# A change to a kernel

A Trainium2 kernel in Tile for eight cores. Each change is traced through the code before it is run; then its result is given, and at the end why.

## The inputs

From the reference program:

~~~python
kernel_name = 'mk_recurrent_d1_jaxref_r8_bebc3c'
~~~

The reference program's inputs, by name, type and shape, before any split over the cores:

~~~text
L0_attn_x: bfloat16 [16, 512, 128]
L0_attn_norm_gamma: bfloat16 [128]
L0_attn_norm_beta: bfloat16 [128]
L0_attn_in_w: bfloat16 [128, 512]
L0_attn_in_b: bfloat16 [512]
L0_attn_dw_w: bfloat16 [256, 7]
L0_attn_dw_b: bfloat16 [256]
L0_attn_log_decay: bfloat16 [256]
L0_attn_mix_w: bfloat16 [256, 256]
L0_attn_mix_b: bfloat16 [256]
L0_attn_out_w: bfloat16 [256, 128]
L0_attn_out_b: bfloat16 [128]
L0_ffn_Wr: bfloat16 [128, 8]
L0_ffn_Wg: bfloat16 [8, 128, 512]
L0_ffn_Wu: bfloat16 [8, 128, 512]
L0_ffn_Wd: bfloat16 [8, 512, 128]
~~~

## The kernel

This version passes the check below. Lines that stand in the diff are not repeated here, as marked.

~~~python
# ... lines 1 to 3 stand in the diff
from concourse.masks import make_identity, make_upper_triangular
F32 = mybir.dt.float32
BF = mybir.dt.bfloat16
I32 = mybir.dt.int32
ACT = mybir.ActivationFunctionType
OP = mybir.AluOpType
AX = mybir.AxisListType
ET = mybir.EngineType
NE, HID, T, KC = 8, 512, 512, 7
CAP = 104
EPS = 1e-5
DSCALE = float(1.0 / (12.0 ** 0.5))
def input_shard_spec():
    return {"L0_attn_x": (("core_a", "core_b", "hbm"), None, None)}
def kernel(tc, ins, outs):
    groups = [list(range(8))]
    with (
        tc.sbuf_pool(name="const", bufs=1) as cp,
        tc.sbuf_pool(name="work", bufs=3) as kp,
        tc.psum_pool(name="ps", bufs=1) as pp,
    ):
        recv = cp.tile([128, 16, 512], BF, name="recv")
        with tc.collective(replica_groups=groups, sems=3, shared_outs=[recv[:]]) as cc:
            Kern(tc, ins, outs[0], cc, recv, cp, kp, pp).run()
class Kern:
    def __init__(self, tc, ins, out, cc, recv, cp, kp, pp):
        self.tc, self.nc, self.ins, self.out = tc, tc.nc, ins, out
        self.cc, self.recv, self.cp, self.kp, self.pp = cc, recv, cp, kp, pp
    def t(self, shape, dt, name):
        return self.cp.tile(shape, dt, name=name)
    def mm(self):
        return self.pp.tile([128, 512], F32, name="mm", tag="mm", bufs=4)
# ... lines 36 to 46 stand in the diff
        self.X = t([128, 8, 128], BF, "X")
        for s in range(2):
            (D if s == 0 else S).dma_start(out=self.X[:, 4 * s : 4 * s + 4, :], in_=ins["L0_attn_x"][s].rearrange("(p n) c -> p n c", n=4))
        def vec(nm, k, eng):
            v = t([128, k], BF, "v_" + nm)
            eng.dma_start(out=v[:], in_=ins["L0_attn_" + nm][:].rearrange("(k p) -> p k", p=128))
            return v
        self.inw = t([128, 512], BF, "inw")
        D.dma_start(out=self.inw[:], in_=ins["L0_attn_in_w"][:, :])
        self.wr = t([128, NE], BF, "wr")
# ... lines 57 to 69 stand in the diff
        self.oub = t([128, 128], BF, "oub")
        D.dma_start(out=self.oub[:], in_=ins["L0_attn_out_b"][:].partition_broadcast(128))
        self.wg, self.wu, self.wd = [], [], []
        for e in range(NE):
            a, b, d = t([128, HID], BF, f"wg{e}"), t([128, HID], BF, f"wu{e}"), t([128, 4, 128], BF, f"wd{e}")
            D.dma_start(out=a[:], in_=ins["L0_ffn_Wg"][e])
            D.dma_start(out=b[:], in_=ins["L0_ffn_Wu"][e])
            D.dma_start(out=d[:], in_=ins["L0_ffn_Wd"][e].rearrange("(p k) c -> p k c", k=4))
            self.wg.append(a)
            self.wu.append(b)
            self.wd.append(d)
# ... lines 81 to 326 stand in the diff
        pt = self.trp()
        for i in range(k):
            P.transpose(pt[0:CAP, i, :], self.Gw[:, n0 + i, e, :], self.ident[:])
        V.tensor_copy(self.GT[:, e, n0:n1, :], pt[0:CAP, 0:k, :])
    def experts(self, n0, n1):
        nc, kp = self.nc, self.kp
# ... lines 333 to 340 stand in the diff
                for j in range(2):
                    n = n0 + 2 * g + j
                    P.matmul(px[:, g * CAP : g * CAP + CAP], self.xn1[:, n, :], self.G[:, n, :, e], start=(j == 0), stop=(j == 1))
            xg = kp.tile([128, 2 * CAP], BF, name="xg")
            S.copy(xg[:, 0:W], px[:, 0:W])
            return xg
        def up(e, xg):
            h = kp.tile([128, 4, 2 * CAP], BF, name="h")
            nk = 2 if ng == 2 else 4
            for kk in range(4 // nk):
                pg, pu = self.mm(), self.mm()
                for ps, w in ((pg, self.wg[e]), (pu, self.wu[e])):
                    for j in range(nk):
                        P.matmul(ps[:, j * W : j * W + W], w[:, nk * kk + j : HID : 4], xg[:, 0:W], start=True, stop=True)
                sl = kp.tile([128, 4 * CAP], BF, name="sl")
                S.activation(sl[:, 0 : nk * W], pg[:, 0 : nk * W], ACT.Silu)
                V.tensor_tensor(h[:, nk * kk : nk * kk + nk, 0:W], pu[:, 0 : nk * W].rearrange("p (j w) -> p j w", j=nk),
                                sl[:, 0 : nk * W].rearrange("p (j w) -> p j w", j=nk), OP.mult)
            return h
        def down(e, h):
            pe = self.sm()
            for g in range(ng):
                for k in range(4):
                    P.matmul(pe[0:CAP, g * 128 : g * 128 + 128], h[:, k, g * CAP : g * CAP + CAP], self.wd[e][:, k, :], start=(k == 0), stop=(k == 3))
            eo = kp.tile([CAP, 2, 128], BF, name="eo")
# ... lines 366 to 371 stand in the diff
                    P.matmul(acc[:, i * 128 : i * 128 + 128], self.GT[:, e, n0 + i, :], eo[:, g, :], start=False, stop=(e == NE - 1 and i == n1 - n0 - 1))
        xg = gather(0)
        pd = ps = None
        for e in range(NE):
# ... lines 376 to 383 stand in the diff
            if pd is not None:
# ... lines 385 to 393 stand in the diff
        o = self.t([128, k, 128], BF, f"o{n0}")
        V.tensor_tensor(o[:], self.sr[:, n0:n1, :], sg[:, 0:k, :], OP.mult)
        V.tensor_tensor(o[:], o[:], self.X[:, n0:n1, :], OP.add)
        self.o = o
        yield
    def send(self, o, n0, n1, idx, last):
        tc, nc, cc, recv, out = self.tc, self.nc, self.cc, self.recv, self.out
        s, a, b = n0 // 4, n0 % 4, (n1 - 1) % 4 + 1
        eng = [ET.Pool, ET.SP] + ([ET.Activation] if last else [])
        for arm in tc.SwitchCoreId(eng):
            me = arm.logical % 8
            base = arm.logical - me
            phys0 = logical_to_physical_core_id(base, arm.node_id_4)
            if me:
                p0 = PhysicalAddress.from_phys(phys0 % 128, node_id=arm.node_id_4)
                cc.remote_dma(
                    recv[:, 2 * me + s, a * 128 : b * 128],
                    o[:].rearrange("p n c -> p (n c)"),
                    remote_sem=cc.sems[idx],
                    pid=p0.pnc,
                    routing_id=p0.rid,
                    dma_engine_mask=get_dma_mask_from_physical(int(arm) % 128, phys0 % 128),
                )
            else:
                ov = out[:, :, :].rearrange("q (p n) c -> p q n c", n=4)
                nc.sync.dma_start(out=ov[:, s, a:b, :], in_=o[:])
                if idx == 0:
                    cc.wait_entry_barrier(synchronizes=[recv[:]])
                inc = 0
                for r in range(1, 8):
                    pr = logical_to_physical_core_id(base + r, arm.node_id_4) % 128
                    inc += bin(get_dma_mask_from_physical(pr, phys0 % 128)).count("1")
                cc.wait_inc(cc.sems[idx], inc, acquire=[recv[:]])
                for r in range(1, 8):
                    (nc.scalar if last and r % 2 == 0 else nc.sync).dma_start(
                        out=ov[:, 2 * r + s, a:b, :], in_=recv[:, 2 * r + s, a * 128 : b * 128].rearrange("p (n c) -> p n c", c=128))
    def warm(self, n):
        ps = self.mm()
# ... lines 432 to 468 stand in the diff
~~~

## The check

Each version is built for the chip and then run in the instruction-level simulator with its race detector on. The run must end, and the outputs must be finite and agree with the reference within bounds. A version can fail by a data race, a semaphore race, a deadlock, NaN or inf, wrong values, a read of memory that it has not written, or a refusal by the build. The simulator fills memory that was never written with NaN and refuses most reads of bytes that still belong to an earlier tile. Tile gives a tile its slot at its first write; tiles of one tag take their slots in the order in which the code first writes them, while other ready work may be reordered; a deadlock over slots is found when the kernel is built. The race detector takes semaphore waits and drains, with what follows from them, as order. Queue order serves between TensorE's matmuls and transposes, except in the row-tile case below; on another engine it does not order a compute instruction's write after an earlier compute instruction's read, whatever the distance. It also counts as data races, when nothing orders them, two engines on one PSUM bank and 32-partition quadrant, reads included; two matmuls from different row tiles of one tiling mode into one bank and quadrant; and two Pool instructions in which different Q7 cores both read or both write the same 16 partitions, the cores being counted from each operand's start partition. A wait on an engine's compute instruction covers its earlier compute instructions. Most reads of SBUF or PSUM bytes last written under another tensor's name are refused, padding included.

## Change 1, to the kernel above

~~~diff
--- before.py
+++ after.py
@@ -1,3 +1,4 @@
+import concourse.bass as bass
 import concourse.tile as tile
 from concourse import mybir
 from concourse.libnrt import get_dma_mask_from_physical, logical_to_physical_core_id, PhysicalAddress
@@ -36,11 +37,9 @@
     def sm(self):
         return self.pp.tile([128, 512], F32, name="sm", tag="sm", bufs=2)
     def trp(self):
-        if not hasattr(self, "trb"):
-            self.trb = self.pp.tile([128, 2, 4, 128], BF, name="trb", tag="tr", bufs=1)
-            self.tri = 0
-        self.tri ^= 1
-        return self.trb[:, self.tri]
+        return self.pp.tile([128, 4, 128], BF, name="trp", tag="tr", bufs=1)
+    def mmt(self):
+        return self.pp.tile([128, 4, 128], BF, name="mmt", tag="mm", bufs=4)
     def load(self):
         nc, ins, t = self.nc, self.ins, self.t
         S, D = nc.scalar, nc.sync
@@ -57,13 +56,13 @@
         S.dma_start(out=self.wr[:], in_=ins["L0_ffn_Wr"][:, :])
         self.gam = vec("norm_gamma", 1, D)
         self.bet = vec("norm_beta", 1, D)
+        self.inb = vec("in_b", 4, D)
         self.dww = t([128, 2, KC], BF, "dww")
-        S.dma_start(out=self.dww[:], in_=ins["L0_attn_dw_w"][:, :].rearrange("(m p) k -> p m k", p=128))
-        self.inb = vec("in_b", 4, D)
-        self.ldc = vec("log_decay", 2, S)
+        D.dma_start(out=self.dww[:], in_=ins["L0_attn_dw_w"][:, :].rearrange("(m p) k -> p m k", p=128))
+        self.ldc = vec("log_decay", 2, D)
         self.mxw = t([128, 2, 256], BF, "mxw")
         D.dma_start(out=self.mxw[:], in_=ins["L0_attn_mix_w"][:, :].rearrange("(m p) k -> p m k", p=128))
-        self.dwb = vec("dw_b", 2, S)
+        self.dwb = vec("dw_b", 2, D)
         self.mxb = vec("mix_b", 2, D)
         self.ouw = t([128, 2, 128], BF, "ouw")
         D.dma_start(out=self.ouw[:], in_=ins["L0_attn_out_w"][:, :].rearrange("(m p) k -> p m k", p=128))
@@ -81,246 +80,268 @@
     def consts(self):
         nc, t = self.nc, self.t
         G, V, S = nc.gpsimd, nc.vector, nc.scalar
-        warm = t([128, 1], F32, "warm")
-        V.memset(warm[:], 0.0)
-        S.activation(warm[:], warm[:], ACT.Silu)
         self.zer = t([128, 512], BF, "zer")
         V.memset(self.zer[:], 0.0)
+        wm = t([128, 1], F32, "wm")
+        V.memset(wm[:], 0.0)
+        S.activation(wm[:], wm[:], ACT.Silu)
+        self.ones = t([128, 128], BF, "ones")
+        V.memset(self.ones[:], 1.0)
         self.ident = t([128, 128], BF, "ident")
         make_identity(nc, self.ident[:])
         self.tie = t([128, NE], F32, "tie")
         G.iota(self.tie[:], [[-1, NE]], base=NE, channel_multiplier=0, allow_small_or_imprecise_dtypes=True)
         self.ltri = t([128, 128], BF, "ltri")
         make_upper_triangular(nc, self.ltri[:], 1.0, diag=False)
-        self.ones = t([128, 128], BF, "ones")
-        V.memset(self.ones[:], 1.0)
         self.iota = t([128, CAP, NE], BF, "iota")
         G.iota(self.iota[:], [[1, CAP], [0, NE]], base=1, channel_multiplier=0, allow_small_or_imprecise_dtypes=True)
         self.accD = t([128, 8, 128], BF, "accD")
-        G.memset(self.accD[:], 0.0)
-    def prep(self):
-        nc, t = self.nc, self.t
-        G, V, S, P = nc.gpsimd, nc.vector, nc.scalar, nc.tensor
-        self.inws = t([128, 512], BF, "inws")
-        V.tensor_scalar(self.inws[:], self.inw[:], self.gam[:, 0:1], None, OP.mult)
-        ps = self.sm()
-        for j in range(4):
-            P.matmul(ps[:, j : j + 1], self.inw[:, j * 128 : (j + 1) * 128], self.bet[:, 0:1], start=True, stop=True)
-        self.ub = t([128, 4], F32, "ub")
-        V.tensor_tensor(self.ub[:], ps[:, 0:4], self.inb[:], OP.add)
-        self.ubh = t([128, 2], F32, "ubh")
-        V.tensor_scalar(self.ubh[:], self.ub[:, 0:2], 0.5, None, OP.mult)
-        th = t([128, 2], F32, "thd")
-        S.activation(th[:], self.ldc[:], ACT.Tanh, scale=0.5)
-        self.dec = t([128, 2], F32, "dec")
-        V.tensor_scalar(self.dec[:], th[:], 0.5, 0.5, OP.mult, OP.add)
-    def prep2(self):
-        nc, t = self.nc, self.t
-        G, V, S, P = nc.gpsimd, nc.vector, nc.scalar, nc.tensor
-        dwf = t([128, 2, KC], F32, "dwf")
-        V.tensor_copy(dwf[:], self.dww[:])
-        self.diag = t([128, 2, KC, 128], BF, "diag")
-        for m in range(2):
-            for k in range(KC):
-                (G if m else V).tensor_scalar(self.diag[:, m, k, :], self.ident[:], dwf[:, m, k : k + 1], None, OP.mult)
-        self.cbias = t([128, 2], F32, "cbias")
-        V.tensor_tensor(self.cbias[:], self.dwb[:], self.mxb[:], OP.add)
-        self.ouwh = t([128, 2, 128], BF, "ouwh")
-        G.tensor_scalar(self.ouwh[:], self.ouw[:], 0.5, None, OP.mult)
-    def ln_tiles(self):
-        t = self.t
         self.st = t([128, 8, 6], F32, "st")
         self.mv = t([128, 8, 2], F32, "mv")
         self.rr = t([128, 2, 8], F32, "rr")
         self.nmr = t([128, 8], F32, "nmr")
         self.xn1 = t([128, 8, 128], BF, "xn1")
         self.xn2 = t([128, 8, 128], BF, "xn2")
-    def ln(self, s):
-        nc, t = self.nc, self.t
-        G, V, S, P = nc.gpsimd, nc.vector, nc.scalar, nc.tensor
+        self.xT = t([128, 8, 128], BF, "xT")
+        self.sr = t([128, 8, 128], BF, "sr")
+        self.xo = t([128, 8, 128], BF, "xo")
+        self.G = t([128, 8, CAP, NE], BF, "G")
+        self.Gw = t([128, 8, NE, CAP], BF, "Gw")
+        self.GT = t([CAP, NE, 8, 128], BF, "GT")
+        self.vb = [t([128, 2, T + 8], BF, f"vb{s}") for s in range(2)]
+        for s in range(2):
+            V.memset(self.vb[s][:, :, 0:8], 0.0)
+        self.diag = t([128, 2, KC, 128], BF, "diag")
+        self.dwf = t([128, 2, KC], F32, "dwf")
+        self.dec = t([128, 2], F32, "dec")
+        self.thd = t([128, 2], F32, "thd")
+        self.cbias = t([128, 2], F32, "cbias")
+        self.inws = t([128, 512], BF, "inws")
+        self.ub = t([128, 4], F32, "ub")
+        self.ubh = t([128, 2], F32, "ubh")
+        self.cs = t([128, NE], F32, "cs")
+        self.ouwh = t([128, 2, 128], BF, "ouwh")
+    def mix(self, a, b):
+        for i in range(max(len(a), len(b))):
+            if i < len(a):
+                a[i]()
+            if i < len(b):
+                b[i]()
+    def stats(self, s):
+        V = self.nc.vector
+        r = range(4 * s, 4 * s + 4)
+        return [lambda n=n: V.bn_stats(self.st[:, n, :], self.X[:, n, :]) for n in r] + [
+            lambda n=n: V.bn_aggr(self.mv[:, n, :], self.st[:, n, :]) for n in r]
+    def rstd(self, s):
+        V, t = self.nc.vector, self.t
         a = slice(4 * s, 4 * s + 4)
-        for n in range(4 * s, 4 * s + 4):
-            V.bn_stats(self.st[:, n, :], self.X[:, n, :])
-        for n in range(4 * s, 4 * s + 4):
-            V.bn_aggr(self.mv[:, n, :], self.st[:, n, :])
         var = self.mv[:, a, 1]
-        ve = t([128, 2, 4], F32, f"ve{s}")
-        V.tensor_scalar(ve[:, 0, :], var, EPS, None, OP.add)
-        V.scalar_tensor_tensor(ve[:, 1, :], ve[:, 0, :], EPS, var, OP.mult, OP.add)
-        y = t([128, 2, 4], F32, f"ynr{s}")
-        w = t([128, 2, 4], F32, f"wnr{s}")
-        V.tensor_scalar(y[:].bitcast(I32), ve[:].bitcast(I32), -0.5, 1596981241.0, OP.mult, OP.add)
+        ve, y, w = (t([128, 2, 4], F32, f"{k}{s}") for k in ("ve", "ynr", "wnr"))
+        L = [
+            lambda: V.tensor_scalar(ve[:, 0, :], var, EPS, None, OP.add),
+            lambda: V.scalar_tensor_tensor(ve[:, 1, :], ve[:, 0, :], EPS, var, OP.mult, OP.add),
+            lambda: V.tensor_scalar(y[:].bitcast(I32), ve[:].bitcast(I32), -0.5, 1596981241.0, OP.mult, OP.add),
+        ]
         for it, (ca, cb) in enumerate(((-0.703952253, 1.681914091), (-0.5, 1.5))):
-            V.scalar_tensor_tensor(w[:], y[:], ca, y[:], OP.mult, OP.mult)
-            V.tensor_tensor(w[:], w[:], ve[:], OP.mult)
-            V.scalar_tensor_tensor(self.rr[:, :, a] if it == 1 else y[:], w[:], cb, y[:], OP.add, OP.mult)
-        for n in range(4 * s, 4 * s + 4):
-            V.tensor_scalar(self.xn2[:, n, :], self.X[:, n, :], self.mv[:, n, 0:1], self.rr[:, 1, n : n + 1], OP.subtract, OP.mult)
-    def ln1(self, s):
+            o = self.rr[:, :, a] if it == 1 else y[:]
+            L += [
+                lambda ca=ca: V.scalar_tensor_tensor(w[:], y[:], ca, y[:], OP.mult, OP.mult),
+                lambda: V.tensor_tensor(w[:], w[:], ve[:], OP.mult),
+                lambda cb=cb, o=o: V.scalar_tensor_tensor(o, w[:], cb, y[:], OP.add, OP.mult),
+            ]
+        return L
+    def norm2(self, s):
+        V = self.nc.vector
+        return [lambda n=n: V.tensor_scalar(self.xn2[:, n, :], self.X[:, n, :], self.mv[:, n, 0:1], self.rr[:, 1, n : n + 1], OP.subtract, OP.mult)
+                for n in range(4 * s, 4 * s + 4)]
+    def norm1(self, s):
         V, S = self.nc.vector, self.nc.scalar
         a = slice(4 * s, 4 * s + 4)
         V.scalar_tensor_tensor(self.nmr[:, a], self.mv[:, a, 0], -1.0, self.rr[:, 0, a], OP.mult, OP.mult)
         for n in range(4 * s, 4 * s + 4):
             S.activation(self.xn1[:, n, :], self.X[:, n, :], ACT.Identity, bias=self.nmr[:, n : n + 1], scale=self.rr[:, 0, n : n + 1])
-    def raw_t(self):
-        nc, t = self.nc, self.t
-        S, P = nc.scalar, nc.tensor
-        self.xT = t([128, 8, 128], BF, "xT")
-        for s in range(2):
-            px = self.trp()
-            for n in range(4):
-                P.transpose(px[:, n, :], self.X[:, 4 * s + n, :], self.ident[:])
-            S.copy(self.xT[:, 4 * s : 4 * s + 4, :], px[:])
-    def router(self):
-        nc, t = self.nc, self.t
-        G, V, S, P = nc.gpsimd, nc.vector, nc.scalar, nc.tensor
-        pcs = self.sm()
-        P.matmul(pcs[:, 0:NE], self.ones[:], self.wr[:], start=True, stop=True)
-        cs = t([128, NE], F32, "cs")
-        V.tensor_copy(cs[:], pcs[:, 0:NE])
+        self.nc.gpsimd.tensor_tensor(self.xo[:, a, :], self.xn1[:, a, :], self.oub[:].unsqueeze(1).to_broadcast([128, 4, 128]), OP.add)
+    def raw_t(self, s):
+        S, P = self.nc.scalar, self.nc.tensor
+        px = self.mmt()
+        for n in range(4):
+            P.transpose(px[:, n, :], self.X[:, 4 * s + n, :], self.ident[:])
+        S.copy(self.xT[:, 4 * s : 4 * s + 4, :], px[:])
+    def prep(self):
+        V, S, P = self.nc.vector, self.nc.scalar, self.nc.tensor
+        ps = self.sm()
+        for j in range(4):
+            P.matmul(ps[:, j : j + 1], self.inw[:, j * 128 : (j + 1) * 128], self.bet[:, 0:1], start=True, stop=True)
+        P.matmul(ps[:, 8 : 8 + NE], self.ones[:], self.wr[:], start=True, stop=True)
+        S.activation(self.thd[:], self.ldc[:], ACT.Tanh, scale=0.5)
+        L = [
+            lambda: V.tensor_tensor(self.ub[:], ps[:, 0:4], self.inb[:], OP.add),
+            lambda: V.tensor_copy(self.cs[:], ps[:, 8 : 8 + NE]),
+            lambda: V.tensor_scalar(self.ubh[:], self.ub[:, 0:2], 0.5, None, OP.mult),
+            lambda: V.tensor_copy(self.dwf[:], self.dww[:]),
+            lambda: V.tensor_scalar(self.dec[:], self.thd[:], 0.5, 0.5, OP.mult, OP.add),
+        ]
+        return L
+    def diags(self, m, eng):
+        return [lambda k=k: eng.tensor_scalar(self.diag[:, m, k, :], self.ident[:], self.dwf[:, m, k : k + 1], None, OP.mult) for k in range(KC)]
+    def logits(self):
+        P = self.nc.tensor
         plg = self.sm()
         for n in range(8):
             P.matmul(plg[:, n * NE : n * NE + NE], self.xT[:, n, :], self.wr[:], start=True, stop=True)
+        self.plg = plg
+    def route1(self):
+        V, t = self.nc.vector, self.t
         sh = [128, 8, NE]
-        lg = t(sh, F32, "lg")
-        V.tensor_tensor(lg[:], self.mv[:, :, 0].unsqueeze(2).to_broadcast(sh), cs[:].unsqueeze(1).to_broadcast(sh), OP.mult)
-        V.tensor_tensor(lg[:], plg[:, 0 : 8 * NE].rearrange("p (n e) -> p n e", e=NE), lg[:], OP.subtract)
+        self.sh = sh
+        lg, lg2 = t(sh, F32, "lg"), t(sh, F32, "lg2")
         tb = self.tie[:].unsqueeze(1).to_broadcast(sh)
+        L = [
+            lambda: V.tensor_tensor(lg[:], self.mv[:, :, 0].unsqueeze(2).to_broadcast(sh), self.cs[:].unsqueeze(1).to_broadcast(sh), OP.mult),
+            lambda: V.tensor_tensor(lg[:], self.plg[:, 0 : 8 * NE].rearrange("p (n e) -> p n e", e=NE), lg[:], OP.subtract),
+        ]
         def first_max(src, sfx):
-            m = t([128, 8], F32, f"m{sfx}")
-            V.tensor_reduce(m[:], src, AX.X, OP.max)
-            eq = t(sh, F32, f"eq{sfx}")
-            V.tensor_tensor(eq[:], src, m[:].unsqueeze(2).to_broadcast(sh), OP.is_equal)
-            V.tensor_tensor(eq[:], eq[:], tb, OP.mult)
-            q = t([128, 8], F32, f"q{sfx}")
-            V.tensor_reduce(q[:], eq[:], AX.X, OP.max)
-            oh = t(sh, F32, f"oh{sfx}")
-            V.tensor_tensor(oh[:], tb, q[:].unsqueeze(2).to_broadcast(sh), OP.is_equal)
-            return m, oh
-        m1, o1 = first_max(lg[:], "a")
-        lg2 = t(sh, F32, "lg2")
-        V.scalar_tensor_tensor(lg2[:], o1[:], -3.0e38, lg[:], OP.mult, OP.add)
-        m2, o2 = first_max(lg2[:], "b")
-        A = t(sh, BF, "A")
-        V.tensor_tensor(A[:], o1[:], o2[:], OP.add)
-        pos = self.sm()
+            m, q = t([128, 8], F32, f"m{sfx}"), t([128, 8], F32, f"q{sfx}")
+            eq, oh = t(sh, F32, f"eq{sfx}"), t(sh, F32, f"oh{sfx}")
+            return m, oh, [
+                lambda: V.tensor_reduce(m[:], src, AX.X, OP.max),
+                lambda: V.tensor_tensor(eq[:], src, m[:].unsqueeze(2).to_broadcast(sh), OP.is_equal),
+                lambda: V.tensor_tensor(eq[:], eq[:], tb, OP.mult),
+                lambda: V.tensor_reduce(q[:], eq[:], AX.X, OP.max),
+                lambda: V.tensor_tensor(oh[:], tb, q[:].unsqueeze(2).to_broadcast(sh), OP.is_equal),
+            ]
+        self.m1, self.o1, la = first_max(lg[:], "a")
+        self.m2, self.o2, lb = first_max(lg2[:], "b")
+        self.A = t(sh, BF, "A")
+        L += la + [lambda: V.scalar_tensor_tensor(lg2[:], self.o1[:], -3.0e38, lg[:], OP.mult, OP.add)] + lb
+        L += [lambda: V.tensor_tensor(self.A[:], self.o1[:], self.o2[:], OP.add)]
+        return L
+    def place(self):
+        V, P, t = self.nc.vector, self.nc.tensor, self.t
+        A = self.A
+        pos, cnt = self.sm(), self.sm()
         posv = pos[:, 0:64].rearrange("p (n e) -> p n e", e=NE)
         P.matmul(pos[:, 0:64], self.ltri[:], A[:].rearrange("p n e -> p (n e)"), start=True, stop=False)
         P.matmul(posv[:, 1::2, :], self.ones[:], A[:, 0::2, :], start=False, stop=True)
-        cnt = self.sm()
         cntv = cnt[:, 0:32].rearrange("p (n e) -> p n e", e=NE)
         P.matmul(cntv, self.ones[:], A[:, 0::2, :], start=True, stop=False)
         P.matmul(cntv, self.ones[:], A[:, 1::2, :], start=False, stop=True)
-        self.pm = t(sh, BF, "pm")
-        V.scalar_tensor_tensor(self.pm[:], posv, 1.0, A[:], OP.add, OP.mult)
+        self.pm = t(self.sh, BF, "pm")
         cmx = t([128, 1], F32, "cmx")
-        V.tensor_reduce(cmx[:], cnt[:, 0:32], AX.X, OP.max)
         self.flag = t([1, 1], I32, "flag")
-        V.tensor_scalar(self.flag[:], cmx[0:1, :], float(CAP), None, OP.is_gt)
-        df = t([128, 8], F32, "df")
-        V.tensor_tensor(df[:], m1[:], m2[:], OP.subtract)
-        V.tensor_tensor(df[:], df[:], self.rr[:, 0, :], OP.mult)
-        th = t([128, 8], F32, "thw")
+        return [
+            lambda: V.scalar_tensor_tensor(self.pm[:], posv, 1.0, A[:], OP.add, OP.mult),
+            lambda: V.tensor_reduce(cmx[:], cnt[:, 0:32], AX.X, OP.max),
+            lambda: V.tensor_scalar(self.flag[:], cmx[0:1, :], float(CAP), None, OP.is_gt),
+        ]
+    def weights(self):
+        V, S, G, t, sh = self.nc.vector, self.nc.scalar, self.nc.gpsimd, self.t, self.sh
+        df, th = t([128, 8], F32, "df"), t([128, 8], F32, "thw")
+        w1, w2 = t([128, 8], F32, "w1"), t([128, 8], F32, "w2")
+        G.tensor_tensor(df[:], self.m1[:], self.m2[:], OP.subtract)
+        G.tensor_tensor(df[:], df[:], self.rr[:, 0, :], OP.mult)
         S.activation(th[:], df[:], ACT.Tanh, scale=0.5)
-        w1, w2 = t([128, 8], F32, "w1"), t([128, 8], F32, "w2")
-        V.tensor_scalar(w1[:], th[:], 0.5, 0.5, OP.mult, OP.add)
-        V.tensor_scalar(w2[:], th[:], -0.5, 0.5, OP.mult, OP.add)
-        G.tensor_tensor(o1[:], o1[:], w1[:].unsqueeze(2).to_broadcast(sh), OP.mult)
-        G.tensor_tensor(o2[:], o2[:], w2[:].unsqueeze(2).to_broadcast(sh), OP.mult)
+        G.tensor_scalar(w1[:], th[:], 0.5, 0.5, OP.mult, OP.add)
+        G.tensor_scalar(w2[:], th[:], -0.5, 0.5, OP.mult, OP.add)
+        G.tensor_tensor(self.o1[:], self.o1[:], w1[:].unsqueeze(2).to_broadcast(sh), OP.mult)
+        G.tensor_tensor(self.o2[:], self.o2[:], w2[:].unsqueeze(2).to_broadcast(sh), OP.mult)
         self.cw = t(sh, BF, "cw")
-        G.tensor_tensor(self.cw[:], o1[:], o2[:], OP.add)
-        self.G = t([128, 8, CAP, NE], BF, "G")
-        self.Gw = t([128, 8, NE, CAP], BF, "Gw")
-        self.GT = t([CAP, NE, 8, 128], BF, "GT")
-    def onehot(self, n):
-        V, G = self.nc.vector, self.nc.gpsimd
-        sh = [128, CAP, NE]
-        V.tensor_tensor(self.G[:, n], self.iota[:], self.pm[:, n, :].unsqueeze(1).to_broadcast(sh), OP.is_equal)
-        G.tensor_tensor(self.Gw[:, n].rearrange("p e j -> p j e"), self.G[:, n], self.cw[:, n, :].unsqueeze(1).to_broadcast(sh), OP.mult)
-    def attn_tiles(self):
-        t = self.t
-        self.xnT = [t([128, T], BF, f"xnT{s}") for s in range(2)]
-        self.vb = [t([128, 2, T + 8], BF, f"vb{s}") for s in range(2)]
-        self.sr = t([128, 8, 128], BF, "sr")
-        self.xo = t([128, 8, 128], BF, "xo")
-        for s in range(2):
-            self.nc.vector.memset(self.vb[s][:, :, 0:8], 0.0)
-    def attn(self, s):
-        nc, t = self.nc, self.t
-        G, V, S, P = nc.gpsimd, nc.vector, nc.scalar, nc.tensor
-        pt = self.trp()
+        G.tensor_tensor(self.cw[:], self.o1[:], self.o2[:], OP.add)
+    def inproj(self, s):
+        S, P, t = self.nc.scalar, self.nc.tensor, self.t
+        pt = self.mmt()
         for n in range(4):
             P.transpose(pt[:, n, :], self.xn2[:, 4 * s + n, :], self.ident[:])
-        xnT, vb = self.xnT[s], self.vb[s]
-        S.copy(xnT[:].rearrange("c (p n) -> c p n", n=4), pt[:, 0:4, :].rearrange("c n p -> c p n"))
+        xnT = t([128, T], BF, f"xnT{s}")
+        S.copy(xnT[:].rearrange("c (p n) -> c p n", n=4), pt[:].rearrange("c n p -> c p n"))
         tg = t([128, 2, T], BF, f"tg{s}")
-        sc = t([128, 2, T], BF, f"sc{s}")
         for m in range(2):
             pv = self.mm()
             P.matmul(pv[:], self.inws[:, 256 + m * 128 : 384 + m * 128], xnT[:], start=True, stop=True)
-            S.activation(vb[:, m, 8:], pv[:], ACT.Identity, bias=self.ub[:, 2 + m : 3 + m])
-            V.tensor_tensor_scan(sc[:, m, :], self.dec[:, m : m + 1].to_broadcast([128, T]), vb[:, m, 8:], 0.0, OP.mult, OP.add)
+            S.activation(self.vb[s][:, m, 8:], pv[:], ACT.Identity, bias=self.ub[:, 2 + m : 3 + m])
         for m in range(2):
             pg = self.mm()
             P.matmul(pg[:], self.inws[:, m * 128 : 128 + m * 128], xnT[:], start=True, stop=True)
             S.activation(tg[:, m, :], pg[:], ACT.Tanh, bias=self.ubh[:, m : m + 1], scale=0.5)
-        self.st_at = (tg, sc, vb)
-    def attn_out(self, s):
-        nc, t = self.nc, self.t
-        G, V, S, P = nc.gpsimd, nc.vector, nc.scalar, nc.tensor
-        tg, sc, vb = self.st_at
-        tg1 = t([128, 2, T], BF, f"tg1{s}")
-        V.tensor_scalar(tg1[:], tg[:], 1.0, None, OP.add)
-        a = slice(4 * s, 4 * s + 4)
-        G.tensor_tensor(self.xo[:, a, :], self.xn1[:, a, :], self.oub[:].unsqueeze(1).to_broadcast([128, 4, 128]), OP.add)
-        gv = t([128, 2, T], BF, f"gv{s}")
+        return tg
+    def scan(self, s):
+        V, t = self.nc.vector, self.t
+        sc = t([128, 2, T], BF, f"sc{s}")
+        return sc, [lambda m=m: V.tensor_tensor_scan(sc[:, m, :], self.dec[:, m : m + 1].to_broadcast([128, T]), self.vb[s][:, m, 8:], 0.0, OP.mult, OP.add)
+                    for m in range(2)]
+    def conv(self, s):
+        P = self.nc.tensor
+        pcs = []
         for m in range(2):
             pc = self.mm()
             for k in range(KC):
-                P.matmul(pc[:], self.diag[:, m, k, :], vb[:, m, 2 + k : 2 + k + T], start=(k == 0), stop=False)
+                P.matmul(pc[:], self.diag[:, m, k, :], self.vb[s][:, m, 2 + k : 2 + k + T], start=(k == 0), stop=False)
+            pcs.append(pc)
+        return pcs
+    def mixin(self, pcs, sc):
+        P = self.nc.tensor
+        for m in range(2):
             for q in range(2):
-                P.matmul(pc[:], self.mxw[:, q, m * 128 : m * 128 + 128], sc[:, q, :], start=False, stop=(q == 1))
-            V.scalar_tensor_tensor(gv[:, m, :], pc[:], self.cbias[:, m : m + 1], tg1[:, m, :], OP.add, OP.mult)
+                P.matmul(pcs[m][:], self.mxw[:, q, m * 128 : m * 128 + 128], sc[:, q, :], start=False, stop=(q == 1))
+    def gate(self, s, pcs, tg):
+        V, t = self.nc.vector, self.t
+        gv = t([128, 2, T], BF, f"gv{s}")
+        return gv, [lambda: V.tensor_scalar(tg[:], tg[:], 1.0, None, OP.add)] + [
+            lambda m=m: V.scalar_tensor_tensor(gv[:, m, :], pcs[m][:], self.cbias[:, m : m + 1], tg[:, m, :], OP.add, OP.mult) for m in range(2)]
+    def yproj(self, s, gv):
+        V, P = self.nc.vector, self.nc.tensor
         py = self.mm()
         for n in range(4):
             for m in range(2):
                 P.matmul(py[:, n * 128 : n * 128 + 128], gv[:, m, n:T:4], self.ouwh[:, m, :], start=(m == 0), stop=(m == 1))
-        V.tensor_tensor(self.sr[:, a, :], py[:].rearrange("p (n c) -> p n c", n=4), self.xo[:, a, :], OP.add)
+        a = slice(4 * s, 4 * s + 4)
+        return [lambda: V.tensor_tensor(self.sr[:, a, :], py[:].rearrange("p (n c) -> p n c", n=4), self.xo[:, a, :], OP.add)]
+    def onehot(self, n):
+        V = self.nc.vector
+        return lambda: V.tensor_tensor(self.G[:, n], self.iota[:], self.pm[:, n, :].unsqueeze(1).to_broadcast([128, CAP, NE]), OP.is_equal)
+    def wonehot(self, n):
+        self.nc.gpsimd.tensor_tensor(self.Gw[:, n], self.G[:, n].rearrange("p j e -> p e j"), self.cw[:, n, :].unsqueeze(2).to_broadcast([128, NE, CAP]), OP.mult)
     def overflow(self):
-        tc, nc, t = self.tc, self.nc, self.t
-        G, V, S, P = nc.gpsimd, nc.vector, nc.scalar, nc.tensor
-        fv = nc.values_load(self.flag[0:1, 0:1], engines=[ET.PE, ET.DVE, ET.Activation], min_val=0, max_val=1,
+        tc, nc, t, ins = self.tc, self.nc, self.t, self.ins
+        V, S, P, D, G = nc.vector, nc.scalar, nc.tensor, nc.sync, nc.gpsimd
+        fv = nc.values_load(self.flag[0:1, 0:1], min_val=0, max_val=1,
                             skip_runtime_bounds_check_because="a comparison writes 0 or 1")
         cwo = t([128, 8, NE], F32, "cwo")
-        x1T = t([128, T], BF, "x1T")
-        acc = t([128, 4, 128], F32, "accf")
+        cwe = t([128, 8], F32, "cwe")
+        x1T = t([128, 2, 4, 128], BF, "x1T")
+        acc = t([128, 8, 128], F32, "accf")
         hh = t([128, 4, T], BF, "hh")
         sl = t([128, T], BF, "slo")
+        a, b, d = t([128, HID], BF, "wgo"), t([128, HID], BF, "wuo"), t([128, 4, 128], BF, "wdo")
         with tc.If(fv > 0, preferred_fallthrough_block=False):
             V.scalar_tensor_tensor(cwo[:], self.pm[:], float(CAP), self.cw[:], OP.is_gt, OP.mult)
+            V.memset(acc[:], 0.0)
             for s in range(2):
-                p1 = self.trp()
+                p1 = self.mmt()
                 for n in range(4):
                     P.transpose(p1[:, n, :], self.xn1[:, 4 * s + n, :], self.ident[:])
-                V.tensor_copy(x1T[:], p1[:, 0:4, :].rearrange("c n p -> c (n p)"))
-                for e in range(NE):
+                V.tensor_copy(x1T[:, s], p1[:])
+            with tc.For_i(0, NE) as e:
+                D.dma_start(out=a[:], in_=ins["L0_ffn_Wg"][bass.ds(e, 1)].rearrange("o c h -> c (o h)"))
+                D.dma_start(out=b[:], in_=ins["L0_ffn_Wu"][bass.ds(e, 1)].rearrange("o c h -> c (o h)"))
+                D.dma_start(out=d[:], in_=ins["L0_ffn_Wd"][bass.ds(e, 1)].rearrange("o (p k) c -> p (o k) c", k=4))
+                V.tensor_copy(cwe[:], cwo[:, :, bass.ds(e, 1)].rearrange("p n o -> p (n o)"))
+                for s in range(2):
+                    xr = x1T[:, s].rearrange("c n p -> c (n p)")
                     for k in range(4):
                         pg, pu = self.mm(), self.mm()
-                        P.matmul(pg[:], self.wg[e][:, k:HID:4], x1T[:], start=True, stop=True)
-                        P.matmul(pu[:], self.wu[e][:, k:HID:4], x1T[:], start=True, stop=True)
+                        P.matmul(pg[:], a[:, k:HID:4], xr, start=True, stop=True)
+                        P.matmul(pu[:], b[:, k:HID:4], xr, start=True, stop=True)
                         S.activation(sl[:], pg[:], ACT.Silu)
                         V.tensor_tensor(hh[:, k, :], pu[:], sl[:], OP.mult)
                     pe = self.mm()
                     for n in range(4):
                         for k in range(4):
-                            P.matmul(pe[:, n * 128 : n * 128 + 128], hh[:, k, n * 128 : n * 128 + 128], self.wd[e][:, k, :], start=(k == 0), stop=(k == 3))
+                            P.matmul(pe[:, n * 128 : n * 128 + 128], hh[:, k, n * 128 : n * 128 + 128], d[:, k, :], start=(k == 0), stop=(k == 3))
                     for n in range(4):
-                        w = cwo[:, 4 * s + n, e : e + 1]
-                        if e == 0:
-                            V.tensor_scalar(acc[:, n, :], pe[:, n * 128 : n * 128 + 128], w, None, OP.mult)
-                        else:
-                            V.scalar_tensor_tensor(acc[:, n, :], pe[:, n * 128 : n * 128 + 128], w, acc[:, n, :], OP.mult, OP.add)
-                V.tensor_copy(self.accD[:, 4 * s : 4 * s + 4, :], acc[:])
+                        q = 4 * s + n
+                        V.scalar_tensor_tensor(acc[:, q, :], pe[:, n * 128 : n * 128 + 128], cwe[:, q : q + 1], acc[:, q, :], OP.mult, OP.add)
+            V.tensor_copy(self.accD[:], acc[:])
     def gt(self, n0, n1, e):
         V, P = self.nc.vector, self.nc.tensor
         k = n1 - n0
@@ -333,8 +354,7 @@
         G, V, S, P = nc.gpsimd, nc.vector, nc.scalar, nc.tensor
         ng = (n1 - n0) // 2
         W = ng * CAP
-        acc = self.pp.tile([128, 512], F32, name="acc", tag="acc", bufs=1)
-        P.matmul(acc[:, 0 : (n1 - n0) * 128], self.ident[:], self.zer[:, 0 : (n1 - n0) * 128], start=True, stop=False)
+        box = []
         def gather(e):
             px = self.sm()
             for g in range(ng):
@@ -366,6 +386,12 @@
             S.copy(eo[:, 0:ng, :], pe[0:CAP, 0 : ng * 128].rearrange("p (g c) -> p g c", g=ng))
             return eo
         def scatter(e, eo):
+            if not box:
+                box.append(self.pp.tile([128, 512], F32, name="acc", tag="acc", bufs=1))
+                P.matmul(box[0][:, 0 : (n1 - n0) * 128], self.ident[:], self.zer[:, 0 : (n1 - n0) * 128], start=True, stop=False)
+            acc = box[0]
+            if e == 4:
+                P.matmul(acc[:, 0 : (n1 - n0) * 128], self.ident[:], self.accD[:, n0:n1, :].rearrange("p n c -> p (n c)"), start=False, stop=False)
             for g in range(ng):
                 for j in range(2):
                     i = 2 * g + j
@@ -376,8 +402,6 @@
             nx = gather(e + 1) if e + 1 < NE else None
             h = up(e, xg)
             self.gt(n0, n1, e)
-            if e == 4:
-                P.matmul(acc[:, 0 : (n1 - n0) * 128], self.ident[:], self.accD[:, n0:n1, :].rearrange("p n c -> p (n c)"), start=False, stop=False)
             if ps is not None:
                 scatter(*ps)
                 ps = None
@@ -385,9 +409,9 @@
                 ps = (pd[0], down(*pd))
             pd, xg = (e, h), nx
             yield
-        if ps is not None:
-            scatter(*ps)
+        scatter(*ps)
         scatter(pd[0], down(*pd))
+        acc = box[0]
         sg = self.t([128, 4, 128], BF, f"sg{n0}")
         k = n1 - n0
         S.activation(sg[:, 0:k, :], acc[:, 0 : k * 128].rearrange("p (n c) -> p n c", n=k), ACT.Silu, scale=DSCALE)
@@ -432,37 +456,79 @@
         for _ in range(n):
             self.nc.tensor.matmul(ps[:], self.zer[:, 0:128], self.zer[:], start=True, stop=True)
     def run(self):
+        with self.tc.manual_schedule(engines={ET.PE, ET.Activation, ET.DVE, ET.Pool}):
+            self.go()
+    def go(self):
+        V, G = self.nc.vector, self.nc.gpsimd
+        def each(L):
+            for f in L:
+                f()
         self.load()
         self.consts()
-        self.ln_tiles()
-        self.attn_tiles()
         self.warm(8)
-        self.raw_t()
-        self.ln(0)
-        self.prep()
-        self.attn(0)
-        self.ln(1)
-        self.router()
-        self.prep2()
-        self.ln1(0)
-        self.ln1(1)
-        self.attn_out(0)
+        each(self.stats(0))
+        self.raw_t(0)
+        self.raw_t(1)
+        pre = self.prep()
+        self.logits()
+        inws = lambda: V.tensor_scalar(self.inws[:], self.inw[:], self.gam[:, 0:1], None, OP.mult)
+        self.mix(self.rstd(0), [inws] + self.stats(1))
+        each(self.norm2(0))
+        tg0 = self.inproj(0)
+        self.mix(self.rstd(1), pre + self.diags(0, V))
+        each(self.norm2(1))
+        each(self.diags(1, G))
+        G.tensor_tensor(self.cbias[:], self.dwb[:], self.mxb[:], OP.add)
+        G.tensor_scalar(self.ouwh[:], self.ouw[:], 0.5, None, OP.mult)
+        G.memset(self.accD[:], 0.0)
+        sc0, f_sc0 = self.scan(0)
+        each(f_sc0)
+        tg1 = self.inproj(1)
+        pc0 = self.conv(0)
+        self.norm1(0)
+        self.norm1(1)
+        r = self.route1()
+        self.mixin(pc0, sc0)
+        gv0, f_gv0 = self.gate(0, pc0, tg0)
+        self.mix(r, f_gv0)
+        pl = self.place()
+        each(pl)
+        pc1 = self.conv(1)
+        self.weights()
+        f_y0 = self.yproj(0, gv0)
+        sc1, f_sc1 = self.scan(1)
+        each(f_sc1)
+        each(f_y0)
+        for n in range(4):
+            self.onehot(n)()
+            self.wonehot(n)
+        self.mixin(pc1, sc1)
+        gv1, f_gv1 = self.gate(1, pc1, tg1)
+        each(f_gv1)
+        each(self.yproj(1, gv1))
         self.overflow()
-        self.attn(1)
-        for n in range(4):
-            self.onehot(n)
-        self.attn_out(1)
-        for n in range(4, 8):
-            self.onehot(n)
+        hot = [(lambda n=n: (self.onehot(n)(), self.wonehot(n))) for n in range(4, 8)]
         pieces = [(0, 4), (4, 6), (6, 8)]
-        late = None
+        late = prev = None
         for i, (n0, n1) in enumerate(pieces):
             it = self.experts(n0, n1)
+            next(it)
+            if prev is not None:
+                next(prev)
+                late = (self.o, *pieces[i - 1])
             next(it)
             next(it)
             if late is not None:
                 self.send(*late, i - 1, False)
-            for _ in it:
-                pass
-            late = (self.o, n0, n1)
-        self.send(*late, len(pieces) - 1, True)
+                late = None
+            for e in range(3, NE):
+                if hot:
+                    hot.pop(0)()
+                next(it)
+            prev = it
+        next(prev)
+        self.send(self.o, *pieces[-1], len(pieces) - 1, True)
+    def warm(self, n):
+        ps = self.mm()
+        for _ in range(n):
+            self.nc.tensor.matmul(ps[:], self.zer[:, 0:128], self.zer[:], start=True, stop=True)
~~~

### Trace

1. Hunks in order.
- Import: `bass` is added for `bass.ds`.
- `trp` becomes a fresh tile under tag `tr` (1 buffer). `mmt` adds a BF `[128, 4, 128]` tile under tag `mm` (4 buffers).
- `load`: dww, ldc and dwb move to the sync queue, and inb is loaded ahead of dww.
- `consts` and phases: persistent tiles (`ub`, `ubh`, `dec`, `cs`, `inws`, `diag`, `vb`, `G`, `Gw`, `GT`, others) are allocated in `consts`. Phase methods now often return lists of lambdas on DVE, to be run later by `mix` or `each`.
- `overflow`: a `For_i` over experts, weights reloaded by DMA, `accD` copied once.
- `experts`/`scatter`: the `acc` tile is made at the first scatter, and the accD seed moves into `scatter` at e == 4.
- `run`/`go`: manual schedule on PE, Activation, DVE and Pool, a new call order, and a second identical `warm`.

2. PSUM totals. `mm` 4 + `sm` 2 + `tr` 1 + `acc` 1 = 8 banks, and a BF tile of 1,024 bytes pads to one bank. The eight banks are full but not exceeded.

3. Could the `sm` slots lock under a fixed order? `prep` takes sm#1 (`ps`) and `logits` takes sm#2 (`plg`). The readers of `ps` are lambdas in `pre`, and the reader of `plg` is the second lambda of `route1`. `place` asks for sm#3 and sm#4 after `self.mix(self.rstd(1), pre + ...)` and `self.mix(r, f_gv0)`, so both older tiles have had their readers issued. Neither reader stands behind the matmuls of `place`, so no cycle is found.

4. Could the `mm` slots lock? warm is #1, raw_t #2 and #3, and inproj(0) takes #4 (pt), #5 and #6 (pv), #7 and #8 (pg). Each has its Activation reader issued before the next is needed. `conv(0)` leaves two tiles open until `gate(0)`, which is mixed in before `conv(1)` takes two more. `yproj(0)` takes one while pc1 is open, so at most three are live. That fits four slots.

5. The deferred lambdas now need a producer check per tile: does every lambda run before the first read of what it writes? In `prep`:
`lambda: V.tensor_tensor(self.ub[:], ps[:, 0:4], self.inb[:], OP.add)`
`lambda: V.tensor_scalar(self.ubh[:], self.ub[:, 0:2], 0.5, None, OP.mult)`
`prep` emits the matmuls and the Tanh, then does `return L`. Nothing in it calls the lambdas. `go` stores the list: `pre = self.prep()`.

6. The order in `go` after that:
`self.logits()`
`self.mix(self.rstd(0), [inws] + self.stats(1))`
`each(self.norm2(0))`
`tg0 = self.inproj(0)`
`self.mix(self.rstd(1), pre + self.diags(0, V))`
The list `[inws] + self.stats(1)` holds inws and eight statistics instructions; `pre` is not in it. The list `rstd(0)` has 3 + 6 = 9 entries and touches ve, y, w and rr only. `pre` is first used in the line after `inproj(0)`.

7. What `inproj(0)` emits directly, with no lambda: for m = 0,
`S.activation(self.vb[s][:, m, 8:], pv[:], ACT.Identity, bias=self.ub[:, 2 + m : 3 + m])`
reads `ub` column 2, and m = 1 reads column 3. The second loop has `bias=self.ubh[:, m : m + 1]`, reading `ubh` columns 0 and 1. These four ACTIVATEs are traced before any instruction writes either tile.

8. Is there an earlier writer of those bytes? `consts` has only `self.ub = t([128, 4], F32, "ub")` and `self.ubh = t([128, 2], F32, "ubh")`, with no memset beside them. The memsets there cover zer, wm, ones and the first 8 columns of `vb`. Pool `cp` has bufs=1 and each name is its own tile, so no other name fills them. In the removed code the old `prep` issued both writes at once, and the old `run` called `self.prep()` before `self.attn(0)`; that order is gone.

9. Could Tile hold the read for the later write? Dependencies follow the access history in code order, so a read traced first has no producer to wait on. The later DVE write becomes the one that must wait for the read. The Activation engine is also in the manual schedule, in code order. The ACTIVATE therefore takes as bias a tile that has not been written and, by the rule of slots at first write, has no slot yet. An ACTIVATE computes `func(scale * in + bias)` with a per-partition bias operand, as the Trainium skill's ScalarE page states, so the operand is really consumed. This holds on every schedule and every input.

10. The other deferred tiles, briefly. `inws` is written in the mix before `inproj(0)`. `dwf` is the fourth entry of `pre`, ahead of the first diag entry (the sixth in the list). `diags(1, G)`, `scan(0)` with `dec`, and `conv(0)` come after that mix. `cs` is in `pre` before `route1`'s lambdas. `inproj(1)` also comes after `pre`, so its `ub` reads are sound. Only slab 0 is hit.

11. Does the routing order hold? `pm` comes from `each(pl)` and `cw` from `weights()`, both before the first `onehot`/`wonehot`. The later one-hots 4 to 7 are popped at e = 3, 4, 5 and 6 of piece (0, 4). Piece (4, 6) begins gathering tiles 4 and 5 only after that loop.

12. Does the generator stay in step? Three `next` calls and five in the loop give eight yields, e = 0 to 7. The ninth, `next(prev)`, runs the tail that sets `self.o`, after e = 0 of the following piece. The new piece's first scatter is in its e = 2 trip, so `acc` is asked for after the old piece's Silu has been issued. That ordering is consistent with one `acc` buffer.

13. `overflow`: `accD` is memset on Pool in `go` before it, `cwo` is written before the loop, `acc` is memset and `x1T` is filled for both s. The three weight tiles are loaded inside the loop before use. How the builder treats this loop within the manual schedule is not shown.

14. Weighing. The slot, routing and generator questions gave no fault. One fault is certain and comes early: the first `vb` ACTIVATE of `inproj(0)` reads `self.ub`, and the Tanh ones read `self.ubh`, while their only writers sit in `pre`, which `go` runs one line later. If the read were let through, unwritten memory would be NaN, but the read itself is met before any NaN could reach an output. The forecast is a failure by a read of memory never written.

Verdict before the run: it reads memory that it has not written, or goes out of bounds (chance of passing: 3 in 100).

### Result

The version read memory that it had not written, or went out of bounds.

~~~text
concourse.bass_interp.WorkerFailure: Worker process crashed during simulation: 1 (exit code 1), 2 (exit code 1), 3 (exit code 1), 4 (exit code 1), 5 (exit code 1), 6 (exit code 1), 7 (exit code 1), 8 (exit code 1)
Worker 1 raised RuntimeError: Attempt to read data for sbuf tensor ub_228 (id: 72) accessed memory that's uninitialized
(The other workers' errors are in this exception's `raised`, and on stderr.)
~~~

## Trying a fix

Steps 5 to 9 already found this fault. The message's `ub_228` is `self.ub`, read as bias in `inproj(0)` while its writer waits in `pre` until the next line of `go`; `ubh` has the same slip. A repair must run both writers before `inproj(0)`.

~~~diff
--- before.py
+++ after.py
@@ -473,8 +473,8 @@
         self.logits()
         inws = lambda: V.tensor_scalar(self.inws[:], self.inw[:], self.gam[:, 0:1], None, OP.mult)
-        self.mix(self.rstd(0), [inws] + self.stats(1))
+        self.mix(self.rstd(0), [inws] + self.stats(1) + pre)
         each(self.norm2(0))
         tg0 = self.inproj(0)
-        self.mix(self.rstd(1), pre + self.diags(0, V))
+        self.mix(self.rstd(1), self.diags(0, V))
         each(self.norm2(1))
         each(self.diags(1, G))
~~~

All five entries of `pre` now come before `inproj(0)`, so `ub` and `ubh` have producers and `dwf` still precedes every diag. Their inputs come from loads and from matmuls and a Tanh already issued, so the fixed order gains no cycle. No tile or bank is added. The first failure hid everything later: the conditional with its loop, the interleaved pieces and the sends have not been seen to run to the end. Chance of passing: 82 in 100.

The patched version passed the check.

The pass confirms the cause. The patch cures the fault, and the If/`For_i` build was already shown by the failing version reaching the simulator. It gives up the interleaving of `pre` with `rstd(1)`: `cs`, `dwf` and `dec` now also stand ahead of `norm2(0)` on DVE, though `inproj(0)` reads only `ub` and `ubh`. No run shows whether the loop was entered, and the patched version was not run on a chip.

## Why change 1 failed

The rule comes from the check: most reads of memory not yet written are refused, as this bias read was. Tile takes dependencies from accesses in traced order, so a read traced before its writer has nothing to wait for.

In the passing kernel `self.prep()` issued both writes directly before `self.attn(0)`.

A chip would be harmed: the Trainium skill's ScalarE page has ACTIVATE compute `func(scale * in + bias)`, so whatever bytes SBUF held would enter slab 0's values and gates (not run).

The trace in hindsight. Steps 5 to 9 decided it.

The counts hold on recount: `rstd(0)` has 9 entries, `[inws] + self.stats(1)` has 9, `pre` has 5 with `dwf` fourth, and each `experts` generator yields 9 times: 8 in its loop, as step 12 counts, and once after `self.o = o`. Two side remarks are false, without effect on the verdict: step 4's "Each has its Activation reader" does not fit the tile of `warm`, which nothing reads, and step 6's "ve, y, w and rr only" leaves out `mv`, which `rstd` reads through `var`.

Step 9's "has no slot yet" is not borne out by the message, which names a placed sbuf tensor but does not show how it got its place.

The failing version reached the simulator, and that settles two things for the build: step 13's doubt about `For_i` under the manual schedule, and the slot questions of steps 3, 4 and 12, since a deadlock over slots is found when the kernel is built. The patched version then ran to its end with correct values. Whether the simulator entered the loop, which runs only when `flag` is set, is not shown.

To carry over. When a method is changed from issuing instructions to returning lambdas, find for each tile that they write the line where the list is called, and compare it with the place of the first instruction that reads the tile, whether that one is issued directly or stands in another list.
